# A change to a kernel

A Trainium2 kernel in raw Bass. Each change is traced through the code before it is run; then its result is given, and at the end why.

## The inputs

From the reference program:

~~~python
kernel_name = 'mk_xattn_ffn_d1_seqx_r8_8334b7'
~~~

The reference program's inputs, by name, type and shape:

~~~text
x: float32 [32, 56, 128]
ctx_1024: float32 [32, 1500, 128]
mask_Bx1xSxS2_ik1: int32 [32, 1, 56, 1500]
L0_xattn_Wq: float32 [128, 128]
L0_xattn_bq: float32 [128]
L0_xattn_Wk: float32 [128, 128]
L0_xattn_bk: float32 [128]
L0_xattn_Wv: float32 [128, 128]
L0_xattn_bv: float32 [128]
L0_xattn_Wo: float32 [128, 128]
L0_xattn_bo: float32 [128]
L0_ffn_w1: float32 [512, 128]
L0_ffn_w2: float32 [128, 512]
~~~

## The kernel

This version passes the check below. Parts that the changes do not touch are left out, as marked.

~~~python
from contextlib import ExitStack
import concourse.bass as bass
from concourse import mybir
F32 = mybir.dt.float32
F32R = mybir.dt.float32r
BF16 = mybir.dt.bfloat16
I32 = mybir.dt.int32
ALU = mybir.AluOpType
ACT = mybir.ActivationFunctionType
AX = mybir.AxisListType
B, SQ, D = 32, 56, 128
SK = 1500
H = 16
HD = D // H
FF = 4 * D
KC = 125
NC = SK // KC
SEG = 4 * KC
NSEG = SK // SEG
# ... lines 20 to 44 stand in the diff
        kind = word.rstrip("0123456789")
# ... lines 46 to 59 stand in the diff
    out = []
    for slot in base:
        if AHEAD.get(slot[0], 0) in ahead and slot[0] not in OF_PAIR and slot[0] not in ("rows", "hid"):
            out.append(slot)
        out += at.get(slot, [])
# ... lines 65 to 78 stand in the diff
    "last_odd": ahead_only(ODD, (-1, 0)),
    "tail": order("own D O rows0 rows1 H G hid0 hid1 hid2 hid3 U Y"),
}
PREVIOUS = {"lead": "open", "first_even": "lead", "first_odd": "first_even", "even": "odd", "odd": "even",
            "last_even": "odd", "last_odd": "last_even", "tail": "last_odd"}
# ... lines 84 to 90 stand in the diff
    return bank
BANK = {how: banks(FLAT[how]) for how in PASS}
def uses(how, bank):
    return sum(b == bank for b in BANK[how].values())
def fills_before(how, i, bank):
    first = sum(uses(h, bank) for h in ("open", "lead", "first_even", "first_odd"))
    body = uses("even", bank) + uses("odd", bank)
    if how in ("even", "odd"):
        return first + (i - 1) * body + (uses("even", bank) if how == "odd" else 0)
    order = ["open", "lead", "first_even", "first_odd", None, "last_even", "last_odd", "tail"]
    return sum((B // 2 - 2) * body if h is None else uses(h, bank) for h in order[:order.index(how)])
def before(how, slot):
    bank, at = BANK[how][slot], FLAT[how].index(slot)
# ... lines 104 to 110 left out
def xattn_ffn(nc, x, ctx_in, mask, wq, bq, wk, bk, wv, bv, wo, bo, w1, w2, out):
    es = ExitStack()
    with es:
        def sb(name, shape, dt=F32):
            return es.enter_context(nc.sbuf_tensor(name, shape, dt))
        def sem(name):
            return es.enter_context(nc.semaphore(name))
        ident = sb("ident", [128, 128])
        ident_bf = sb("ident_bf", [128, 128], BF16)
# ... lines 120 to 127 stand in the diff
        bv_sb = sb("bv_sb", [D, 1])
        wo_sb = sb("wo_sb", [D, D])
# ... lines 130 to 143 left out
        wtern_bf = sb("wtern_bf", [128, 2, FF], BF16)
        x_rows = sb("x_rows", [PAIR, NT, D])
# ... lines 146 to 173 stand in the diff
        attn = sb("attn", [128, 2, 2, SQ])
        row_n = sb("row_n", [PAIR, 1, D])
# ... lines 176 to 184 left out
        ps_s = es.enter_context(nc.psum_tensor("ps_s", [128, NS, 512], F32))
        ps_v = es.enter_context(nc.psum_tensor("ps_v", [128, 512], F32))
        ps_p = es.enter_context(nc.psum_tensor("ps_p", [128, NBANK, 512], F32))
        x_loaded = [sem("x_loaded0"), sem("x_loaded_rest")]
        wq_loaded = sem("wq_loaded")
# ... lines 190 to 193 left out
        ff_loaded = sem("ff_loaded")
        ctx_loaded = [sem("ctx_loaded0"), sem("ctx_loaded1")]
# ... lines 196 to 201 stand in the diff
        k_hi_ready = sem("k_hi_ready")
        k_lo_ready = sem("k_lo_ready")
        vals_ready = sem("vals_ready")
        mask_biased = sem("mask_biased")
        mask_summed = sem("mask_summed")
        some_found = sem("some_found")
# ... lines 208 to 216 stand in the diff
        shift_placed = [sem("shift_placed0"), sem("shift_placed1")]
        scores_ready = sem("scores_ready")
        exp_done = sem("exp_done")
        pv_done = sem("pv_done")
# ... lines 221 to 230 left out
        xn_copied = sem("xn_copied")
        q_copied = sem("q_copied")
# ... lines 233 to 248 left out
        def batch(i, off=0):
            return 2 * i + off, i + off // 2, off % 2
        def later(bt, n):
            b, k, p = bt
            return b + n, k + (p + n) // 2, (p + n) % 2
        def wait(e, semaphore, value):
            if not isinstance(value, int) or value > 0:
                e.wait_ge(semaphore, value)
        ctx_flat = ctx_in.rearrange("b k d -> (b k d)")
        mask_flat = mask.rearrange("b a q k -> (b a q k)")
# ... lines 259 to 272 left out
        def wait_bank_free(e, slot, how, st):
            last, ago = before(how, slot)
            if last is not None:
                e.wait_ge(left_bank[last[0]], number(last, later(st, -ago)))
        def wait_bank_full(e, slot, how, st):
            k = BANK[how][slot]
            turn = FLAT[how][:FLAT[how].index(slot) + 1]
            e.wait_ge(bank_full[k], fills_before(how, st[1], k) + sum(BANK[how][s] == k for s in turn))
        def steps(e, step):
            step(batch(0, 0), "first_even")
            step(batch(0, 1), "first_odd")
            with e.Fori(1, B // 2 - 1) as i:
                step(batch(i, 0), "even")
                step(batch(i, 1), "odd")
            step(batch(B // 2 - 1, 0), "last_even")
            step(batch(B // 2 - 1, 1), "last_odd")
# ... lines 289 to 325 stand in the diff
                if not isinstance(t, int):
                    at, added = sp.snap(at), sp.snap(added)
                sp.wait_ge(out_ready, added)
                src = x_flat[:, bass.ds(t * D if isinstance(t, int) else sp.snap(t * D), D)]
                sp.dma_start(out_flat[bass.ds(at, rows)].rearrange("(r d) -> r d", d=D), src).then_inc(stored, 16)
            def step(bt):
                b, k, p = bt
                loop = not isinstance(b, int)
                if loop or b + 3 < B:
                    load(later(bt, 3))
                if p == 1 and (loop or b > 1):
# ... lines 337 to 351 stand in the diff
            sp.dma_start(wv_sb[:], wv).then_inc(wv_loaded, 16)
            sp.dma_start(w1_sb[:], w1.rearrange("(a p) i -> p a i", p=128)).then_inc(ff_loaded, 16)
            sp.dma_start(w2_sb[:], w2).then_inc(ff_loaded, 16)
# ... lines 355 to 361 stand in the diff
                for g in range(4):
# ... lines 363 to 369 stand in the diff
                step(batch(i, 0))
                step(batch(i, 1))
            for off in range(4):
# ... lines 373 to 379 stand in the diff
        def _(pool):
            made = 0
            def put(ins):
                nonlocal made
                made += 1
                ins.then_inc(zeroed, 1)
                pool.wait_ge(zeroed, made)
            put(pool.memset(ident[:], 0.0))
            put(pool.affine_select(out=ident[:], in_=ident[:], compare_op=ALU.not_equal, fill=1.0,
                                   base=0, pattern=[[-1, 128]], channel_multiplier=1))
            put(pool.tensor_copy(ident_bf[:], ident[:]))
# ... lines 391 to 396 stand in the diff
                for base, mult in ((0, 1), (HD - 1, -1)):
                    put(pool.affine_select(out=part, in_=part, compare_op=ALU.is_ge, fill=0.0, base=base,
                                           pattern=[[-HD * mult, HH], [0, SQ]], channel_multiplier=mult))
            put(pool.memset(every_eight[:], 1.0))
            for base, mult in ((0, 1), (HD - 1, -1)):
                put(pool.affine_select(out=every_eight[:], in_=every_eight[:], compare_op=ALU.is_ge, fill=0.0,
                                       base=base, pattern=[[-HD * mult, 2 * HD]], channel_multiplier=mult))
            for a in range(2):
# ... lines 405 to 421 stand in the diff
                def put_q(ins):
# ... lines 423 to 447 stand in the diff
            pool.wait_ge(xn_ready, NGRP)
            pool.wait_ge(bo_folded, 1)
            bo_b = bo_sb[:].rearrange("p (a d) -> p a d", a=1).to_broadcast([PAIR, NT, D])
            pool.tensor_tensor(x_rows[:], x_rows[:], bo_b, ALU.add).then_inc(bo_added, 1)
# ... lines 452 to 457 left out
        def _(act):
            act.dma_start(ctx_sb[:, 0], ctx_flat[0:SK * D].rearrange("(c k d) -> k c d", k=KC, d=D))\
# ... lines 460 to 473 stand in the diff
                if kind not in "TKVXG":
                    return
                bank = ps_p[:, BANK[how][slot], :]
                wait_bank_full(act, slot, how, st)
                if kind == "T":
                    act.activation(ctx_t[:, p, n * SEG:(n + 1) * SEG], bank[:, 0:SEG], ACT.Copy)\
# ... lines 480 to 499 stand in the diff
                b, k, p = bt
# ... lines 501 to 507 stand in the diff
                act.activation(wtern[:, 0, :], w1_sb[:].rearrange("p a i -> p (a i)"), ACT.Abs,
                               accum_out=wsum[:, 0:1]).then_inc(wsum_ready, 1)
                act.activation(wtern[:, 1, :], w2_sb[:], ACT.Abs, accum_out=wsum[:, 1:2]).then_inc(wsum_ready, 1)
            def step(bt, how):
# ... lines 512 to 518 stand in the diff
                        sum_weights()
                    elif kind in BANKED:
# ... lines 521 to 527 left out
        def _(pe):
            pe.wait_ge(consts, 1)
            def fill(slot, how, st):
                kind, n = slot
                b, k, p = later(st, AHEAD.get(kind, 0))
                t = pair_of(st)
                bank = ps_p[:, BANK[how][slot], :]
# ... lines 535 to 541 stand in the diff
                if kind == "W":
                    pe.wait_ge(wtern_ready, n + 1)
                if kind == "V" and n == 0 and how == "lead":
# ... lines 545 to 565 left out
                if kind == "K":
                    pe.wait_ge(ctx_t_ready, NSEG * b + n + 1)
# ... lines 568 to 579 stand in the diff
                if kind == "T":
                    for c in range(4):
                        mm = pe.transpose(bank[:, c * KC:(c + 1) * KC], ctx_sb[:, p, 4 * n + c, :],
                                          ident[0:KC, 0:KC])
                elif kind == "K":
                    mm = pe.matmul(bank[:, 0:SEG], wk_sb[:], ctx_t[:, p, n * SEG:(n + 1) * SEG], start=True, stop=True)
                elif kind == "V":
                    for c in range(4):
                        at = (4 * n + c) * KC
# ... lines 589 to 617 stand in the diff
                    for a in range(4):
                        mm = pe.transpose(bank.bitcast(BF16)[:, a * D:(a + 1) * D],
                                          wtern_bf[:, n, a * D:(a + 1) * D], ident_bf[:])
                elif kind == "O":
                    for half in range(2):
                        mm = pe.matmul(bank[0:PAIR, 0:D], attn[:, half].rearrange("p b q -> p (b q)"),
                                       wo_rows[:, half, :], start=(half == 0), stop=(half == 1))
                elif kind == "D":
                    mm = pe.matmul(bank[:, 0:2 * SQ], den_of_row[:], pv_own[:].rearrange("p t q -> p (t q)"),
# ... lines 627 to 629 left out
                elif kind == "H":
                    mm = pe.transpose(bank.bitcast(BF16)[:, 0:PAIR], row_q[:], ident_bf[0:PAIR, 0:PAIR])
                elif kind == "G":
                    mm = pe.matmul(bank[0:PAIR, :], row_t[:], w1t[:], start=True, stop=True)
                elif kind == "U":
                    for a in range(FF // D):
                        mm = pe.transpose(bank.bitcast(BF16)[:, a * PAIR:(a + 1) * PAIR],
                                          hid_q[:, a * D:(a + 1) * D], ident_bf[0:PAIR, 0:PAIR])
                else:
                    for a in range(FF // D):
# ... lines 640 to 674 stand in the diff
                    wait(pe, pv_taken, b)
                pe.wait_ge(vals_ready, NSEG * b + n + 1)
                pe.wait_ge(exp_done, 2 * (NC * b + NG * (n + 1)))
                for c in range(NG * n, NG * (n + 1)):
# ... lines 679 to 692 stand in the diff
                        close_score(bt, n)
                    elif kind == "P":
# ... lines 695 to 702 left out
        def _(dve):
            def chain(semaphore, passed):
                count = 0
                def link(*linked):
                    nonlocal count
                    for ins in linked:
                        ins.then_inc(semaphore, 1)
# ... lines 710 to 727 left out
            def norm_group(g):
                dve.wait_ge(x_loaded[min(g, 1)], 16)
                if g > 1:
                    dve.wait_ge(xn_copied, g - 1)
# ... lines 732 to 735 left out
                ins.then_inc(xn_ready, 1)
# ... lines 737 to 761 left out
            def quantise_hidden(st, part):
# ... lines 763 to 767 left out
                def link(ins):
                    nonlocal hid_done
                    hid_done += 1
                    ins.then_inc(hid_step, 1)
# ... lines 772 to 778 left out
                elif part == 2:
                    dve.tensor_scalar(hid_stat[:, 4:5], hid_stat[:, 1:2], wscale[0:PAIR, 1:2], 1.0 / 127.0,
                                      ALU.mult, ALU.mult)
# ... lines 782 to 802 stand in the diff
                b, k, p = later(st, AHEAD.get(kind, 0))
                t = pair_of(st)
# ... lines 805 to 837 stand in the diff
                        .then_inc(wsum_taken, 1)
                    dve.wait_ge(wsum_taken, 1)
# ... lines 840 to 845 left out
                elif kind == "W":
                    wait_bank_full(dve, slot, how, st)
                    dst = (w1t[:], w2t[:].rearrange("p a o -> p (a o)"))[n]
                    dve.tensor_scalar(dst, bank.bitcast(BF16)[:, 0:FF], -1.0, None, ALU.max).then_inc(wt_copied, 1)
                elif kind == "D":
                    if p == 0:
                        wait(dve, x1_ready, k)
                    wait_bank_full(dve, slot, how, st)
                    dve.reciprocal(recip[:].rearrange("p t q -> p (t q)"), bank[:, 0:2 * SQ]).then_inc(norm_step, 1)
                    dve.wait_ge(norm_step, b + 1)
                    dve.tensor_tensor(attn[:, :, p, :], pv_own[:], recip[:], ALU.mult).then_inc(attn_ready, 1)
                elif kind == "B":
                    wait_bank_full(dve, slot, how, st)
                    dve.tensor_tensor(bo_sb[:], bank[0:PAIR, 0:D], bo_sb[:], ALU.add).then_inc(bo_folded, 1)
                elif kind == "O":
# ... lines 861 to 866 left out
                    dve.tensor_tensor(rows, bank[0:PAIR, 0:D], rows, ALU.add).then_inc(x1_ready, 1)
# ... lines 868 to 875 left out
                elif kind == "Y":
                    wait_bank_full(dve, slot, how, st)
                    if not isinstance(t, int):
                        rows = x_flat[:, bass.ds(t * D, D)]
                    else:
                        rows = x_rows[:, t, :]
                    dve.scalar_tensor_tensor(out=rows, in0=bank[0:PAIR, 0:D], scalar=hid_stat[:, 4:5], in1=rows,
                                             op0=ALU.mult, op1=ALU.add).then_inc(out_ready, 1)
# ... lines 884 to 890 stand in the diff
                dve.wait_ge(pv_done, NSEG * (b + 1))
                wait(dve, attn_ready, b)
                dve.tensor_scalar(pv_own[:], half[0], own_half[:, 0:1], None, ALU.mult).then_inc(pv_half, 1)
                dve.wait_ge(pv_half, b + 1)
                dve.scalar_tensor_tensor(out=pv_own[:], in0=half[1], scalar=own_half[:, 1:2], in1=pv_own[:],
                                         op0=ALU.mult, op1=ALU.add).then_inc(pv_taken, 1)
            def step(st, how):
                for slot in PASS[how]:
                    kind, n = slot
                    if kind == "own":
                        own_values(later(st, -1))
                    elif kind == "some":
                        find_some(later(st, 2))
# ... lines 904 to 910 stand in the diff
                        quantise_hidden(st, n)
                    elif kind == "norm":
                        norm_group(n)
# ... lines 914 to 920 stand in the diff
            step(batch(-1, 0), "open")
            step(batch(-1, 1), "lead")
            dve.wait_ge(wo_loaded, 16 * N_WO)
            dve.tensor_scalar(wo_bv[:], wo_sb[:], bv_sb[:, 0:1], None, ALU.mult).then_inc(wo_scaled, 1)
# ... lines 925 to 944 left out
    for i, (shape, dtype) in enumerate(_OUTS):
# ... lines 946 to 951 left out
~~~

## The check

Each version is built for the chip and then run in the instruction-level simulator with its race detector on. The run must end, and the outputs must be finite and agree with the reference within bounds. A version can fail by a data race, a semaphore race, a deadlock, NaN or inf, wrong values, a read of memory that it has not written, or a refusal by the build. The simulator fills memory that was never written with NaN and refuses most reads of bytes that still belong to an earlier tile.

## Change 1, to the kernel above

~~~diff
--- before.py
+++ after.py
@@ -20,25 +20,27 @@
 HH = H // 2
 HC = HH * SQ
 HR = HH * HD
-ONE = HR + SQ
 PAIR = 2 * SQ
-NBLK = H * SQ // 128
-MID = NBLK // 2
+SLOT = 64
+NPAIR = H // 2
+MROWS = SLOT + SQ
+NM = NPAIR * NSEG
 NV = H // 2
 VT = 4 * HD
 VH = 2 * HD
 NT = B * SQ // PAIR
+NGRP = 4
 BIG = float(2 ** 30)
+LOWEST = -3.0e38
 MAGIC = 1.5 * 2 ** 23
 EPS = 1e-5
 RSQRT_BITS = float(0x5F3759DF)
 AHEAD = {"T": 2, "K": 2, "F": 2, "V": 1, "M": 1, "R": 1, "D": -1,
          "k": 2, "sum": 2, "some": 2, "bias": 2, "neg": 1, "own": -1}
-NGRP = 4
 OF_PAIR = "OHGUY"
 BANKED = "TKFVMRDOHGUYXQZWB"
 TAKEN_BY_DVE = "kFMRQZWDBOHUY"
-COUNT = {"T": 3, "K": 3, "F": 1, "V": 3, "M": 21, "R": 1, "D": 1}
+COUNT = {"T": 3, "K": 3, "F": 1, "V": 3, "M": NM, "R": 1, "D": 1}
 def order(text):
     tokens = []
     for word in text.split():
@@ -46,14 +48,14 @@
         tokens.append((kind, int(word[len(kind):] or 0)))
     return tokens
 EVEN = order("""
-    own T0 s0 s1 s2 D0 f0 T1 f1 f2 M0 S3 M1 M2 S4 M3 M4 S5 S6 S7 M5 S8 sum M6 S9 M7 M8 O0 rows S10
-    T2 M9 S11 k0 K0 S12 M10 S13 P0 M11 S14 M12 S15 M13 M14 S16 some P1 M15 M16 M17 M18 S17 F0 S18 K1
-    M19 S19 S20 k1 M20 neg V0 K2 R0 S21 S22 k2 bias S23 V1 V2 rows1 P2
+    own s0 T0 T1 D0 f0 M0 M1 M2 M3 S1 V0 O0 S2 T2 M4 M5 M6 M7 S3 rows S4 K0 k0 M8 M9 M10 M11 S5 V1 bias0
+    P0 S6 sum some F0 M12 M13 M14 M15 S7 V2 S8 K1 k1 rows1 M16 M17 M18 M19 S9 P1 bias1 S10 M20 M21 M22 M23
+    S11 neg K2 k2 R0 bias2 P2
 """)
 ODD = order("""
-    s0 s1 own s2 T0 T1 f0 f1 M0 f2 M1 M2 M3 S3 H0 S4 S5 M4 S6 S7 M5 sum M6 M7 S8 S9 M8 T2 M9 K0 G0
-    S10 k0 M10 M11 P0 hid M12 hid1 S11 D0 S12 K1 M13 k1 S13 S14 M14 K2 hid2 S15 S16 hid3 M15 S17 S18
-    S19 k2 U0 M16 S20 S21 M17 S22 M18 M19 M20 neg P1 Y0 R0 S23 some bias V0 F0 V1 P2 V2
+    own s0 T0 T1 D0 f0 M0 M1 M2 M3 S1 V0 H0 S2 T2 M4 M5 M6 M7 S3 G0 S4 K0 k0 M8 M9 M10 M11 S5 V1 bias0 hid
+    P0 S6 sum some F0 hid1 M12 M13 M14 M15 S7 V2 hid2 S8 K1 k1 hid3 M16 M17 M18 M19 S9 U0 P1 bias1 S10 Y0 M20 M21 M22 M23
+    S11 neg K2 k2 R0 bias2 P2
 """)
 def with_more(base, more, ahead=(-1, 0, 1, 2)):
     at = {order(word)[0]: order(text) for word, text in more.items()}
@@ -65,14 +67,14 @@
     return out
 def ahead_only(base, ahead):
     return [slot for slot in base if AHEAD.get(slot[0], 0) in ahead]
-LEAD = "T0 T1 T2 " + " ".join(f"M{n}" for n in range(21)) + """ neg R sum some F K0 k0 K1 k1 K2 k2
-    V0 V1 V2 bias"""
+LEAD = "T0 T1 T2 " + " ".join(f"M{n}" for n in range(NM)) + """ neg R sum some F K0 k0 K1 k1 K2 k2
+    V0 V1 V2 bias0 bias1 bias2"""
 PASS = {
-    "open": order("T0 T1 T2 X0 Q0 Q1 sum some F K0 k0 K1 k1 K2 k2 bias"),
+    "open": order("T0 T1 T2 X0 Q0 K0 k0 K1 k1 K2 k2 sum some F bias0 bias1 bias2"),
     "lead": order(LEAD),
-    "first_even": with_more(EVEN, {"s1": "norm1", "S5": "X1 norm2", "S7": "Q2", "S9": "Q3 abs", "S11": "B", "k1": "X2", "S21": "Q4", "S23": "Q5",
-                             "M20": "Z"}, ahead=(0, 1, 2)),
-    "first_odd": with_more(ODD, {"s1": "norm3", "S5": "W0", "S7": "W1", "S11": "X3", "k1": "Q6", "S21": "Q7"}),
+    "first_even": with_more(EVEN, {"S1": "norm1", "S2": "X1 norm2", "S3": "Q1", "S4": "abs", "S5": "B", "K1": "X2", "S10": "Q2",
+                             "M23": "Z"}, ahead=(0, 1, 2)),
+    "first_odd": with_more(ODD, {"S1": "norm3", "S2": "W0", "S3": "W1", "S5": "X3", "K1": "Q3"}),
     "even": EVEN,
     "odd": ODD,
     "last_even": ahead_only(EVEN, (-1, 0, 1)),
@@ -84,7 +86,7 @@
 NBANK = 4
 NS = 3
 NG = 4
-NP = 6
+NP = NC
 FLAT = {how: [s for s in PASS[how] if s[0] in BANKED] for how in PASS}
 def banks(slots):
     bank = {s: (n - len(slots)) % NBANK for n, s in enumerate(slots)}
@@ -120,8 +122,8 @@
         ones_bf = sb("ones_bf", [128, 128], BF16)
         ones_f = sb("ones_f", [128, 128])
         head_of_row = sb("head_of_row", [128, HH, SQ])
-        wq_sb = sb("wq_sb", [D, 2, 2, HR])
-        bq_sb = sb("bq_sb", [D, 2])
+        wq_sb = sb("wq_sb", [D, D])
+        bq_sb = sb("bq_sb", [D, 1])
         wk_sb = sb("wk_sb", [D, D])
         bk_sb = sb("bk_sb", [D, 1])
         wv_sb = sb("wv_sb", [D, D])
@@ -146,28 +148,28 @@
         xn = sb("xn", [PAIR, 2, 4, D])
         xn_stat = sb("xn_stat", [PAIR, 12, 4])
         xnt = sb("xnt", [D, 2, 4 * PAIR])
-        q_dup = sb("q_dup", [128, 2, B * SQ])
+        q_all = sb("q_all", [D, B * SQ])
         ctx_sb = sb("ctx_sb", [KC, 2, NC, D])
         mask_sb = sb("mask_sb", [128, 2, SK], I32)
         ctx_t = sb("ctx_t", [D, 2, SK])
-        k_hi = sb("k_hi", [D, SK], F32R)
-        k_lo = sb("k_lo", [D, SK], F32R)
-        keys1 = sb("keys1", [128, 2, 2, SK], F32R)
-        keys2 = sb("keys2", [128, 2, 2, SK], F32R)
-        vals = sb("vals", [KC, NC, NV, 2, VH])
-        qry1 = sb("qry1", [128, 2, 2, HC], F32R)
-        qry2 = sb("qry2", [128, 2, 2, HC], F32R)
+        k_hi = sb("k_hi", [D, 2, SK], F32R)
+        k_lo = sb("k_lo", [D, 2, SK], F32R)
+        mask_bias = sb("mask_bias", [128, 2, SK], F32R)
+        vals = sb("vals", [KC, 2, NC, NV, 2, VH])
+        qry_hi = sb("qry_hi", [D, 2, HH, SLOT], F32R)
+        qry_lo = sb("qry_lo", [D, 2, HH, SQ], F32R)
+        own_query = sb("own_query", [128, 2, HH, SQ], F32R)
         mask_sum_junk = sb("mask_sum_junk", [128, SK], BF16)
         mask_sum = sb("mask_sum", [128, 1])
         some_key = sb("some_key", [128, 1])
         some_diag = sb("some_diag", [128, SQ], BF16)
-        q_flag = sb("q_flag", [128, 2, SQ])
-        q_hi = sb("q_hi", [HR, 2, SQ], F32R)
-        q_lohi = sb("q_lohi", [128, 2, SQ], F32R)
-        seg_max = sb("seg_max", [128, NBLK, NSEG])
-        neg_max = sb("neg_max", [128, NBLK])
-        qry_mid = sb("qry_mid", [128, 2, 2, 128], F32R)
-        shift = sb("shift", [NBLK, 128], F32R)
+        q_flag = sb("q_flag", [D, SQ])
+        q_hi = sb("q_hi", [D, SQ], F32R)
+        q_lo = sb("q_lo", [D, SQ], F32R)
+        max_junk = sb("max_junk", [128, NBANK, SEG], BF16)
+        seg_max = sb("seg_max", [128, NPAIR, NSEG])
+        neg_max = sb("neg_max", [128, NPAIR])
+        shift = sb("shift", [NPAIR, 2, SLOT], F32R)
         probs = sb("probs", [KC, NP, 2, HC])
         pv_own = sb("pv_own", [128, 2, SQ])
         recip = sb("recip", [128, 2, SQ])
@@ -196,6 +198,7 @@
         mask_loaded = [sem("mask_loaded0"), sem("mask_loaded1")]
         zeroed = sem("zeroed")
         consts = sem("consts")
+        mask_edge = sem("mask_edge")
         filled = sem("filled")
         bank_full = [sem(f"bank_full{k}") for k in range(NBANK)]
         ctx_t_ready = sem("ctx_t_ready")
@@ -208,9 +211,7 @@
         some_diag_ready = sem("some_diag_ready")
         q_flag_ready = sem("q_flag_ready")
         q_step = sem("q_step")
-        keys1_placed = [[sem(f"keys1_placed{p}_half{h}") for h in range(2)] for p in range(2)]
-        keys2_hi_placed = [sem("keys2_hi_placed0"), sem("keys2_hi_placed1")]
-        keys2_lo_placed = [sem("keys2_lo_placed0"), sem("keys2_lo_placed1")]
+        seg_begun = sem("seg_begun")
         seg_done = sem("seg_done")
         neg_max_ready = sem("neg_max_ready")
         shift_ready = sem("shift_ready")
@@ -289,37 +290,29 @@
         block = es.enter_context(nc.Block())
         @block.sync
         def _(sp):
-            def copy(dst, src):
-                return sp.dma_start(dst.bitcast(F32), src.bitcast(F32))
+            def load_mask(dst_b, p):
+                src = mask_flat[bass.ds(dst_b, SQ * SK)].rearrange("(q k) -> q k", k=SK)
+                for at in (0, SLOT):
+                    sp.dma_start(mask_sb[at:at + SQ, p, :], src).then_inc(mask_loaded[p], 16)
             def load(bt):
                 b, k, p = bt
                 at_ctx, at_mask = b * (SK * D), b * (SQ * SK)
-                turned, biased = NSEG * (b - 1), b - 1
+                turned, biased = NSEG * (b - 1), NSEG * (b - 1)
                 if not isinstance(b, int):
                     at_ctx, at_mask = sp.snap(at_ctx), sp.snap(at_mask)
-                    turned, biased = sp.snap(turned), sp.snap(biased)
+                    turned = biased = sp.snap(turned)
                 wait(sp, ctx_t_ready, turned)
                 src = ctx_flat[bass.ds(at_ctx, SK * D)].rearrange("(c k d) -> k c d", k=KC, d=D)
                 sp.dma_start(ctx_sb[:, p], src).then_inc(ctx_loaded[p], 16)
                 wait(sp, mask_biased, biased)
-                src = mask_flat[bass.ds(at_mask, SQ * SK)].rearrange("(q k) -> q k", k=SK)
-                sp.dma_start(mask_sb[HR:ONE, p, :], src).then_inc(mask_loaded[p], 16)
-            def place_keys(bt):
-                b, k, p = bt
-                sp.wait_ge(k_lo_ready, NSEG * (b + 1))
-                wait(sp, scores_ready, 2 * NC * b - 2 * NC)
+                load_mask(at_mask, p)
+            def place_shift(bt):
+                b, k, p = bt
+                sp.wait_ge(shift_ready, b + 1)
                 for h in range(2):
-                    copy(keys1[0:HR, p, h, :], k_hi[HR * h:HR * (h + 1), :]).then_inc(keys1_placed[p][h], 16)
-                sp.wait_ge(mask_biased, b + 1)
-                copy(keys1[HR:ONE, p, 1, :], keys1[HR:ONE, p, 0, :]).then_inc(keys1_placed[p][1], 16)
-                for h in range(2):
-                    copy(keys2[0:HR, p, h, :], k_hi[HR * h:HR * (h + 1), :]).then_inc(keys2_hi_placed[p], 16)
-                for h in range(2):
-                    copy(keys2[HR:128, p, h, :], k_lo[HR * h:HR * (h + 1), :]).then_inc(keys2_lo_placed[p], 16)
-            def place_shift(bt):
-                b, k, p = bt
-                sp.wait_ge(shift_ready, b + 1)
-                sp.dma_start(qry1[ONE:ONE + 1, p, :, :].bitcast(F32), shift[:].bitcast(F32)).then_inc(shift_placed[p], 16)
+                    row = SLOT * h + SQ
+                    sp.dma_start(own_query[row:row + 1, p, :, :].bitcast(F32),
+                                 shift[4 * h:4 * (h + 1), :, 0:SQ].bitcast(F32)).then_inc(shift_placed[p], 16)
             def store(bt):
                 t, rows = pair_of(bt), PAIR * D
                 at, added = t * rows, t + 1
@@ -337,15 +330,12 @@
                     store(bt)
                 if loop or b + 1 < B:
                     place_shift(later(bt, 1))
-                if loop or b + 2 < B:
-                    place_keys(later(bt, 2))
             x_groups = x_v.rearrange("t p d -> p t d")
             sp.dma_start(x_rows[:, 0:4], x_groups[:, 0:4]).then_inc(x_loaded[0], 16)
-            for d in range(2):
-                sp.dma_start(wq_sb[:, :, d, :], wq.rearrange("k (h n) -> k h n", h=2)).then_inc(wq_loaded, 16)
-                for h in range(2):
-                    sp.dma_start(bq_sb[HR * d:HR * (d + 1), h:h + 1],
-                                 bq[HR * h:HR * (h + 1)].rearrange("(p a) -> p a", a=1)).then_inc(wq_loaded, 16)
+            sp.dma_start(wq_sb[:], wq).then_inc(wq_loaded, 16)
+            sp.dma_start(bq_sb[:], bq.rearrange("(p a) -> p a", a=1)).then_inc(wq_loaded, 16)
+            sp.wait_ge(mask_edge, 2)
+            load_mask(0, 0)
             sp.wait_ge(ctx_loaded[0], 16)
             load(batch(0, 1))
             sp.dma_start(x_rows[:, 4:NT], x_groups[:, 4:NT]).then_inc(x_loaded[1], 16)
@@ -355,7 +345,6 @@
             sp.dma_start(wo_sb[:], wo).then_inc(wo_loaded, 16)
             sp.dma_start(bv_sb[:], bv.rearrange("(p a) -> p a", a=1)).then_inc(wo_loaded, 16)
             sp.dma_start(bo_sb[:], bo.rearrange("(a d) -> a d", a=1).to_broadcast([PAIR, D])).then_inc(wo_loaded, 16)
-            place_keys(batch(0, 0))
             load(batch(0, 2))
             sp.wait_ge(halves_known, 1)
             for t in range(2):
@@ -363,7 +352,6 @@
                     at = VH * (4 * t + g)
                     sp.dma_start(wo_rows[VT * g:VT * g + VH, t, :], wo[at:at + VH, :]).then_inc(wo_rows_loaded, 16)
             place_shift(batch(0, 0))
-            place_keys(batch(0, 1))
             step(batch(0, 0))
             step(batch(0, 1))
             with sp.Fori(1, B // 2 - 2) as i:
@@ -373,7 +361,7 @@
                 step(batch(B // 2 - 2, off))
             store(batch(B // 2, 1))
             sp.wait_ge(stored, 16 * NT)
-        N_WQ = 6
+        N_WQ = 2
         N_WO = 3
         N_WO_ROWS = 8
         @block.gpsimd
@@ -391,6 +379,9 @@
             put(pool.memset(ones_f[:], 1.0))
             pool.tensor_copy(ones_bf[:], ones_f[:]).then_inc(consts, 1)
             pool.wait_ge(consts, 1)
+            for n, at in enumerate((32, 96)):
+                pool.memset(mask_sb[at:at + 32, :, :], 0).then_inc(mask_edge, 1)
+                pool.wait_ge(mask_edge, n + 1)
             put(pool.memset(head_of_row[:], 1.0))
             for d in range(2):
                 part = head_of_row[HR * d:HR * (d + 1)]
@@ -405,17 +396,12 @@
                 put(pool.tensor_copy(den_of_row[:].rearrange("p (g a r) -> p g a r", g=4, a=2)[:, :, a, :],
                                      ident[:].rearrange("p (g a r) -> p g a r", g=4, a=2)[:, :, 1, :]))
             pool.memset(wo_rows[:], 0.0).then_inc(halves_known, 1)
-            put(pool.memset(qry_mid[:].bitcast(F32), 0.0))
-            for p in range(2):
-                for h in range(2):
-                    src = ident[HR:ONE, HR:ONE].rearrange("p (a q) -> p a q", a=1).to_broadcast([SQ, HH, SQ])
-                    put(pool.tensor_copy(qry1[HR:ONE, p, h, :].rearrange("p (a q) -> p a q", a=HH), src))
-                for h in range(2):
-                    ins = pool.memset(keys1[96:128, p, h, :].bitcast(F32), 1.0)
-                    if h == 0:
-                        put(ins)
-                ins.then_inc(filled, 1)
-                pool.wait_ge(filled, p + 1)
+            put(pool.memset(qry_hi[:].bitcast(F32), 0.0))
+            for at in (0, SLOT):
+                src = ident[at:at + SQ, at:at + SQ].rearrange("p (a q) -> p a q", a=1).to_broadcast([SQ, HH, SQ])
+                for p in range(2):
+                    pool.tensor_copy(own_query[at:at + SQ, p, :, :], src).then_inc(filled, 1)
+                    pool.wait_ge(filled, 2 * (at // SLOT) + p + 1)
             def q_blocks(bt):
                 b, k, p = bt
                 n = 0
@@ -423,25 +409,15 @@
                     nonlocal n
                     n += 1
                     ins.then_inc(q_step, 1)
-                    pool.wait_ge(q_step, 12 * b + n)
+                    pool.wait_ge(q_step, 4 * b + n)
                 def heads_of(ap):
-                    return ap.bitcast(F32).rearrange("p (a q) -> p a q", a=1).to_broadcast([ap.shape[0], HH, SQ])
+                    return ap.bitcast(F32).rearrange("p (a q) -> p a q", a=1).to_broadcast([D, HH, SQ])
                 pool.wait_ge(q_flag_ready, b + 1)
-                for h in range(2):
-                    for dst, at in ((q_hi, slice(0, HR)), (q_lohi, slice(HR, 128))):
-                        put_q(pool.tensor_tensor(dst[at, h, :], q_flag[at, h, :], ones_f[at, 0:SQ], ALU.mult))
-                    put_q(pool.tensor_tensor(q_lohi[0:HR, h, :], q_flag[0:HR, h, :], q_hi[:, h, :].bitcast(F32),
-                                             ALU.subtract))
-                wait(pool, scores_ready, 2 * NC * (b - 1))
-                for h in range(2):
-                    put_q(pool.tensor_tensor(qry1[0:HR, p, h, :].rearrange("p (a q) -> p a q", a=HH),
-                                             head_of_row[0:HR], heads_of(q_hi[:, h, :]), ALU.mult))
-                    cols = slice(128 * MID, HC) if h == 0 else slice(0, 128 * (MID + 1) - HC)
-                    put_q(pool.tensor_tensor(qry_mid[0:ONE, p, h, 64 * h:64 * (h + 1)],
-                                             qry1[0:ONE, p, h, cols].bitcast(F32), ones_f[0:ONE, 0:64], ALU.mult))
-                for h in range(2):
-                    put_q(pool.tensor_tensor(qry2[:, p, h, :].rearrange("p (a q) -> p a q", a=HH),
-                                             head_of_row[:], heads_of(q_lohi[:, h, :]), ALU.mult))
+                put_q(pool.tensor_tensor(q_hi[:], q_flag[:], ones_f[:, 0:SQ], ALU.mult))
+                put_q(pool.tensor_tensor(q_lo[:], q_flag[:], q_hi[:].bitcast(F32), ALU.subtract))
+                wait(pool, scores_ready, NC * (b - 1))
+                put_q(pool.tensor_tensor(qry_hi[:, p, :, 0:SQ], head_of_row[:], heads_of(q_hi[:]), ALU.mult))
+                put_q(pool.tensor_tensor(qry_lo[:, p, :, :], head_of_row[:], heads_of(q_lo[:]), ALU.mult))
             q_blocks(batch(0, 0))
             q_blocks(batch(0, 1))
             q_blocks(batch(0, 2))
@@ -460,14 +436,12 @@
                 .then_inc(ctx_loaded[0], 16)
             act.dma_start(wk_sb[:], wk).then_inc(wk_loaded, 16)
             act.dma_start(bk_sb[:], bk.rearrange("(p a) -> p a", a=1)).then_inc(wk_loaded, 16)
-            act.dma_start(mask_sb[HR:ONE, 0, :], mask_flat[0:SQ * SK].rearrange("(q k) -> q k", k=SK))\
-                .then_inc(mask_loaded[0], 16)
             def sum_mask(bt):
                 b, k, p = bt
-                act.wait_ge(mask_loaded[p], 16 * (k + 1))
+                act.wait_ge(mask_loaded[p], 32 * (k + 1))
                 wait(act, some_found, b)
-                act.activation(mask_sum_junk[HR:ONE, :], mask_sb[HR:ONE, p, :], ACT.Abs,
-                               accum_out=mask_sum[HR:ONE, :]).then_inc(mask_summed, 1)
+                act.activation(mask_sum_junk[0:SQ, :], mask_sb[0:SQ, p, :], ACT.Abs,
+                               accum_out=mask_sum[0:SQ, :]).then_inc(mask_summed, 1)
             def take(slot, how, st):
                 kind, n = slot
                 b, k, p = later(st, AHEAD.get(kind, 0))
@@ -480,20 +454,17 @@
                         .then_inc(ctx_t_ready, 1)
                 elif kind == "X":
                     if n >= 2:
-                        act.wait_ge(q_copied, 2 * n - 2)
+                        act.wait_ge(q_copied, n - 1)
                     act.activation(xnt[:, n % 2, :], bank[:, 0:4 * PAIR], ACT.Copy).then_inc(xn_copied, 1)
                 elif kind == "G":
                     act.activation(gelu, bank[0:PAIR, :], ACT.Gelu, scale=row_stat[:, 13:14]).then_inc(gelu_done, 1)
                 elif kind == "K":
-                    if n == 0:
-                        wait(act, keys1_placed[1 - p][0], 16 * (k + p))
-                        wait(act, keys1_placed[1 - p][1], 32 * (k + p))
-                        wait(act, keys2_hi_placed[1 - p], 32 * (k + p))
-                    act.activation(k_hi[:, n * SEG:(n + 1) * SEG], bank[:, 0:SEG], ACT.Identity,
+                    wait(act, scores_ready, NC * (b - 2) + NG * (n + 1))
+                    act.activation(k_hi[:, p, n * SEG:(n + 1) * SEG], bank[:, 0:SEG], ACT.Identity,
                                    bias=bk_sb[:, 0:1]).then_inc(k_hi_ready, 1)
                 else:
-                    wait(act, pv_done, NSEG * (b - 1) + n + 1)
-                    act.activation(vals[:, 4 * n:4 * n + 4, :, 0, :].rearrange("p c v r -> p (c v) r"),
+                    wait(act, pv_done, NSEG * (b - 2) + n + 1)
+                    act.activation(vals[:, p, 4 * n:4 * n + 4, :, 0, :].rearrange("p c v r -> p (c v) r"),
                                    bank[0:KC, :].rearrange("p (v r) -> p v r", r=VH), ACT.Copy)\
                         .then_inc(vals_ready, 1)
             def exp(bt, j):
@@ -501,7 +472,7 @@
                 c, h = divmod(j, 2)
                 if h == 0:
                     wait(act, pv_done, NSEG * b + (c - NP) // NG + 1)
-                act.wait_ge(scores_ready, 2 * NC * b + j + 1)
+                act.wait_ge(scores_ready, NC * b + c + 1)
                 act.activation(probs[:, c % NP, h], ps_s[0:KC, j % NS, 0:HC], ACT.Exp).then_inc(exp_done, 1)
             def sum_weights():
                 act.wait_ge(ff_loaded, 32)
@@ -512,7 +483,8 @@
                 for slot in PASS[how]:
                     kind, n = slot
                     if kind in ("S", "f"):
-                        exp(bt, n)
+                        exp(bt, 2 * n)
+                        exp(bt, 2 * n + 1)
                     elif kind == "sum":
                         sum_mask(later(bt, 2))
                     elif kind == "abs":
@@ -535,7 +507,7 @@
                 if kind == "X":
                     pe.wait_ge(xn_ready, n + 1)
                 if kind == "Q":
-                    pe.wait_ge(xn_copied, n // 2 + 1)
+                    pe.wait_ge(xn_copied, n + 1)
                     pe.wait_ge(wq_loaded, 16 * N_WQ)
                 if kind == "Z":
                     pe.wait_ge(wsum_ready, 2)
@@ -568,12 +540,9 @@
                 if kind == "F":
                     pe.wait_ge(some_diag_ready, b + 1)
                 if kind == "M" and n == 0:
-                    pe.wait_ge(mask_biased, b + 1)
-                    pe.wait_ge(keys1_placed[p][0], 16 * (k + 1))
-                    pe.wait_ge(q_step, 12 * b + 7)
-                if kind == "M" and n == MID * NSEG:
-                    pe.wait_ge(keys1_placed[p][1], 32 * (k + 1))
-                    pe.wait_ge(q_step, 12 * b + 10)
+                    pe.wait_ge(q_step, 4 * b + 3)
+                if kind == "M" and n % NPAIR == 0:
+                    pe.wait_ge(k_hi_ready, NSEG * b + n // NPAIR + 1)
                 if kind == "R":
                     pe.wait_ge(neg_max_ready, b + 1)
                 wait_bank_free(pe, slot, how, st)
@@ -589,29 +558,21 @@
                         mm = pe.matmul(bank[0:KC, c * D:(c + 1) * D], ctx_t[:, p, at:at + KC], wv_sb[:],
                                        start=True, stop=True)
                 elif kind == "F":
-                    mm = pe.matmul(bank[:, 0:SQ], ones_bf[HR:ONE, :], some_diag[HR:ONE, :], start=True, stop=True)
+                    mm = pe.matmul(bank[:, 0:SQ], ones_bf[0:SQ, :], some_diag[0:SQ, :], start=True, stop=True)
                 elif kind == "M":
-                    m, s = divmod(n, NSEG)
-                    at = slice(s * SEG, (s + 1) * SEG)
-                    if m == MID:
-                        mm = pe.matmul(bank[:, 0:SEG], qry_mid[0:ONE, p, 0, :], keys1[0:ONE, p, 0, at],
-                                       start=True, stop=False)
-                        mm = pe.matmul(bank[:, 0:SEG], qry_mid[0:ONE, p, 1, :], keys1[0:ONE, p, 1, at],
-                                       start=False, stop=True)
-                    else:
-                        h = m // (MID + 1)
-                        cols = slice(128 * m - HC * h, 128 * (m + 1) - HC * h)
-                        mm = pe.matmul(bank[:, 0:SEG], qry1[0:ONE, p, h, cols], keys1[0:ONE, p, h, at],
-                                       start=True, stop=True)
+                    s, j = divmod(n, NPAIR)
+                    r, g = divmod(j, 4)
+                    rows, a = slice(32 * g, 32 * (g + 1)), 4 * (g % 2) + 2 * r
+                    mm = pe.matmul(bank[0:MROWS, 0:SEG],
+                                   qry_hi[rows, p, a:a + 2, :].rearrange("p a q -> p (a q)")[:, 0:MROWS],
+                                   k_hi[rows, p, s * SEG:(s + 1) * SEG], start=True, stop=True)
                 elif kind == "R":
-                    mm = pe.transpose(bank[0:NBLK, 0:128], neg_max[:], ident[:])
+                    mm = pe.transpose(bank[0:NPAIR, 0:MROWS], neg_max[0:MROWS, :], ident[0:MROWS, 0:MROWS])
                 elif kind == "X":
                     for r in range(4):
                         mm = pe.transpose(bank[:, r * PAIR:(r + 1) * PAIR], xn[:, n % 2, r, :], ident[0:PAIR, 0:PAIR])
                 elif kind == "Q":
-                    g, h = divmod(n, 2)
-                    mm = pe.matmul(bank[:, 0:4 * PAIR], wq_sb[:, h].rearrange("p a n -> p (a n)"),
-                                   xnt[:, g % 2, :], start=True, stop=True)
+                    mm = pe.matmul(bank[:, 0:4 * PAIR], wq_sb[:], xnt[:, n % 2, :], start=True, stop=True)
                 elif kind == "Z":
                     mm = pe.matmul(bank[:, 0:2], ones_f[:], wsum[:], start=True, stop=True)
                 elif kind == "W":
@@ -640,35 +601,37 @@
                         mm = pe.matmul(bank[0:PAIR, 0:D], hid_t[:, a, :], w2t[:, a, :],
                                        start=(a == 0), stop=(a == FF // D - 1))
                 mm.then_inc(bank_full[BANK[how][slot]], 1)
-            def first_pass(bt, c, h, start):
-                b, k, p = bt
-                return pe.matmul(ps_s[0:KC, (2 * c + h) % NS, 0:HC], keys1[0:ONE + 1, p, h, c * KC:(c + 1) * KC],
-                                 qry1[0:ONE + 1, p, h, :], start=start, stop=not start)
-            def second_pass(bt, c, h, start):
-                b, k, p = bt
-                return pe.matmul(ps_s[0:KC, (2 * c + h) % NS, 0:HC], keys2[:, p, h, c * KC:(c + 1) * KC],
-                                 qry2[:, p, h, :], start=start, stop=not start)
-            def score(bt, j):
-                b, k, p = bt
-                c, h = divmod(j, 2)
-                wait(pe, exp_done, 2 * NC * b + j - NS + 1)
-                first_pass(bt, c, h, True)
-                second_pass(bt, c, h, False).then_inc(scores_ready, 1)
-            def open_score(bt, j):
-                b, k, p = bt
-                c, h = divmod(j, 2)
-                if j == 0:
-                    pe.wait_ge(keys2_hi_placed[p], 32 * (k + 1))
-                    pe.wait_ge(keys2_lo_placed[p], 32 * (k + 1))
-                    pe.wait_ge(q_step, 12 * (b + 1))
-                wait(pe, exp_done, 2 * NC * b + j - NS + 1)
-                second_pass(bt, c, h, True)
-            def close_score(bt, j):
-                b, k, p = bt
-                c, h = divmod(j, 2)
-                if j == 0:
-                    pe.wait_ge(shift_placed[p], 16 * (k + 1))
-                first_pass(bt, c, h, False).then_inc(scores_ready, 1)
+            def score(bt, c, first, last):
+                b, k, p = bt
+                at = slice(c * KC, (c + 1) * KC)
+                hi, lo, bias = k_hi[:, p, at], k_lo[:, p, at], mask_bias[:, p, at]
+                q_hi_of, q_lo_of = qry_hi[:, p, :, 0:SQ], qry_lo[:, p, :, :]
+                products = [(hi, q_hi_of, HR), (lo, q_hi_of, HR), (hi, q_lo_of, HR),
+                            (bias, own_query[:, p, :, :], SQ + 1)]
+                for n in range(first, last):
+                    key, query, rows = products[n]
+                    for h in range(2):
+                        part = slice(SLOT * h, SLOT * h + rows)
+                        mm = pe.matmul(ps_s[0:KC, (2 * c + h) % NS, 0:HC].rearrange("k (a q) -> k a q", a=HH),
+                                       key[part, :], query[part], start=(n == 0), stop=(n == 3))
+                return mm
+            def open_score(bt, c):
+                b, k, p = bt
+                if c == 0:
+                    pe.wait_ge(q_step, 4 * (b + 1))
+                if c % NG == 0:
+                    pe.wait_ge(k_lo_ready, NSEG * b + c // NG + 1)
+                wait(pe, exp_done, 2 * (NC * b + c) - 1)
+                score(bt, c, 0, 3)
+            def close_score(bt, c):
+                b, k, p = bt
+                if c == 0:
+                    pe.wait_ge(shift_placed[p], 32 * (k + 1))
+                if c == 0 and isinstance(b, int) and b < 2:
+                    pe.wait_ge(filled, 4)
+                if c % NG == 0:
+                    pe.wait_ge(mask_biased, NSEG * b + c // NG + 1)
+                score(bt, c, 3, 4).then_inc(scores_ready, 1)
             def values(bt, n):
                 b, k, p = bt
                 if n == 0:
@@ -679,14 +642,15 @@
                     for t in range(NV):
                         r, col = 32 * (t % 4), PAIR * (t // 4)
                         src = probs[:, c % NP].rearrange("p h n -> p (h n)")[:, t * PAIR:(t + 1) * PAIR]
-                        mm = pe.matmul(ps_v[r:r + VT, col:col + PAIR], vals[:, c, t].rearrange("p a r -> p (a r)"), src,
+                        mm = pe.matmul(ps_v[r:r + VT, col:col + PAIR], vals[:, p, c, t].rearrange("p a r -> p (a r)"), src,
                                        start=(c == 0 and t < 4), stop=(c == NC - 1), skip_group_check=True)
                 mm.then_inc(pv_done, 1)
             def step(bt, how):
                 for slot in PASS[how]:
                     kind, n = slot
                     if kind == "S":
-                        score(bt, n)
+                        open_score(bt, n)
+                        close_score(bt, n)
                     elif kind == "s":
                         open_score(bt, n)
                     elif kind == "f":
@@ -782,21 +746,23 @@
                     link(dve.tensor_scalar(hid_scaled, gelu, hid_stat[:, 3:4], MAGIC, ALU.mult, ALU.add))
                 else:
                     dve.tensor_scalar(hid_q[:], hid_scaled, MAGIC, None, ALU.subtract).then_inc(hid_q_ready, 1)
-            def bias_mask(bt):
-                b, k, p = bt
-                dve.wait_ge(mask_loaded[p], 16 * (k + 1))
-                if isinstance(b, int) and b < 2:
-                    dve.wait_ge(filled, b + 1)
-                wait(dve, scores_ready, 2 * NC * (b - 1))
-                dve.tensor_scalar(keys1[HR:ONE, p, 0, :], mask_sb[HR:ONE, p, :], 0.0, -BIG,
+            def bias_mask(bt, n):
+                b, k, p = bt
+                at = slice(n * SEG, (n + 1) * SEG)
+                if n == 0:
+                    dve.wait_ge(mask_loaded[p], 32 * (k + 1))
+                    if isinstance(b, int) and b < 2:
+                        dve.wait_ge(mask_edge, 2)
+                wait(dve, scores_ready, NC * (b - 2) + NG * (n + 1))
+                dve.tensor_scalar(mask_bias[0:MROWS + 1, p, at], mask_sb[0:MROWS + 1, p, at], 0.0, -BIG,
                                   ALU.is_equal, ALU.mult).then_inc(mask_biased, 1)
             def find_some(bt):
                 b, k, p = bt
                 dve.wait_ge(mask_summed, b + 1)
-                dve.tensor_scalar(some_key[HR:ONE, :], mask_sum[HR:ONE, :], 0.5, None, ALU.is_gt)\
+                dve.tensor_scalar(some_key[0:SQ, :], mask_sum[0:SQ, :], 0.5, None, ALU.is_gt)\
                     .then_inc(some_found, 1)
                 dve.wait_ge(some_found, b + 1)
-                dve.tensor_scalar(some_diag[HR:ONE, :], ident[HR:ONE, HR:ONE], some_key[HR:ONE, 0:1], None, ALU.mult)\
+                dve.tensor_scalar(some_diag[0:SQ, :], ident[0:SQ, 0:SQ], some_key[0:SQ, 0:1], None, ALU.mult)\
                     .then_inc(some_diag_ready, 1)
             def take(slot, how, st):
                 kind, n = slot
@@ -805,33 +771,35 @@
                 bank = ps_p[:, BANK[how]["K" if kind == "k" else kind, n], :]
                 if kind == "k":
                     dve.wait_ge(k_hi_ready, NSEG * b + n + 1)
-                    if n == 0:
-                        wait(dve, keys2_lo_placed[1 - p], 32 * (k + p))
                     at = slice(n * SEG, (n + 1) * SEG)
-                    dve.scalar_tensor_tensor(out=k_lo[:, at], in0=bank[:, 0:SEG], scalar=bk_sb[:, 0:1],
-                                             in1=k_hi[:, at].bitcast(F32), op0=ALU.add, op1=ALU.subtract)\
+                    dve.scalar_tensor_tensor(out=k_lo[:, p, at], in0=bank[:, 0:SEG], scalar=bk_sb[:, 0:1],
+                                             in1=k_hi[:, p, at].bitcast(F32), op0=ALU.add, op1=ALU.subtract)\
                         .then_inc(k_lo_ready, 1)
                 elif kind == "F":
                     wait_bank_full(dve, slot, how, st)
-                    wait(dve, q_step, 12 * b - 6)
-                    for h in range(2):
-                        ins = dve.tensor_tensor(q_flag[:, h, :], q_dup[:, h, bass.ds(b * SQ, SQ)], bank[:, 0:SQ],
-                                                ALU.mult)
-                    ins.then_inc(q_flag_ready, 1)
+                    wait(dve, q_step, 4 * b - 2)
+                    dve.tensor_tensor(q_flag[:], q_all[:, bass.ds(b * SQ, SQ)], bank[:, 0:SQ], ALU.mult)\
+                        .then_inc(q_flag_ready, 1)
                 elif kind == "M":
-                    m, s = divmod(n, NSEG)
-                    wait_bank_full(dve, slot, how, st)
-                    dve.tensor_reduce(seg_max[:, m, s:s + 1], bank[:, 0:SEG], AX.X, ALU.max)\
+                    s, j = divmod(n, NPAIR)
+                    r, g = divmod(j, 4)
+                    if j == 0:
+                        dve.wait_ge(mask_biased, NSEG * b + s + 1)
+                    wait_bank_full(dve, slot, how, st)
+                    dve.sem_inc(seg_begun, 1)
+                    dve.tensor_tensor_reduce(max_junk[0:MROWS, BANK[how][slot], :], bank[0:MROWS, 0:SEG],
+                                             mask_bias[0:MROWS, p, s * SEG:(s + 1) * SEG].bitcast(F32), 1.0, LOWEST,
+                                             ALU.add, ALU.max, seg_max[0:MROWS, 2 * g + r, s:s + 1])\
                         .then_inc(seg_done, 1)
                 elif kind == "R":
                     wait_bank_full(dve, slot, how, st)
-                    wait(dve, shift_placed[1 - p], 16 * (k + p))
-                    dve.tensor_copy(shift[:], bank[0:NBLK, 0:128]).then_inc(shift_ready, 1)
+                    wait(dve, shift_placed[1 - p], 32 * (k + p))
+                    dve.tensor_scalar(shift[:].rearrange("j s q -> j (s q)")[:, 0:MROWS], bank[0:NPAIR, 0:MROWS],
+                                      -1.0 / BIG, None, ALU.mult).then_inc(shift_ready, 1)
                 elif kind == "Q":
-                    g, h = divmod(n, 2)
-                    wait_bank_full(dve, slot, how, st)
-                    dve.tensor_scalar(q_dup[:, h, g * 4 * PAIR:(g + 1) * 4 * PAIR], bank[:, 0:4 * PAIR],
-                                      bq_sb[:, h:h + 1], float(HD) ** -0.5, ALU.add, ALU.mult).then_inc(q_copied, 1)
+                    wait_bank_full(dve, slot, how, st)
+                    dve.tensor_scalar(q_all[:, n * 4 * PAIR:(n + 1) * 4 * PAIR], bank[:, 0:4 * PAIR],
+                                      bq_sb[:, 0:1], float(HD) ** -0.5, ALU.add, ALU.mult).then_inc(q_copied, 1)
                 elif kind == "Z":
                     wait_bank_full(dve, slot, how, st)
                     dve.tensor_scalar(wscale[:], bank[:, 0:2], 1.0 / (D * FF), EPS, ALU.mult, ALU.max)\
@@ -884,7 +852,8 @@
             def turn_max(bt):
                 b, k, p = bt
                 dve.wait_ge(seg_done, COUNT["M"] * (b + 1))
-                dve.tensor_reduce(neg_max[:], seg_max[:], AX.X, ALU.max, negate=True).then_inc(neg_max_ready, 1)
+                dve.tensor_reduce(neg_max[0:MROWS], seg_max[0:MROWS], AX.X, ALU.max, negate=True)\
+                    .then_inc(neg_max_ready, 1)
             def own_values(bt):
                 b, k, p = bt
                 half = [ps_v[:, 0:2 * PAIR].rearrange("p (t j q) -> p t j q", t=2, j=2)[:, :, j, :] for j in range(2)]
@@ -904,7 +873,7 @@
                     elif kind == "neg":
                         turn_max(later(st, 1))
                     elif kind == "bias":
-                        bias_mask(later(st, 2))
+                        bias_mask(later(st, 2), n)
                     elif kind == "rows":
                         quantise_rows(st, n)
                     elif kind == "hid":
@@ -914,7 +883,8 @@
                     elif kind in TAKEN_BY_DVE:
                         take(slot, how, st)
             norm_group(0)
-            dve.memset(vals[:].rearrange("k c v a r -> k (c v) a r")[:, :, 1, :], 1.0)
+            for p in range(2):
+                dve.memset(vals[:, p].rearrange("k c v a r -> k (c v) a r")[:, :, 1, :], 1.0)
             dve.wait_ge(wq_loaded, 16 * N_WQ)
             dve.wait_ge(wk_loaded, 32)
             dve.wait_ge(consts, 1)
~~~

### Trace

1. The hunks in order.
- Constants: `SLOT=64`, `NPAIR=8`, `MROWS=120`, `NM=24`, `LOWEST`; `COUNT["M"]` goes 21 to 24.
- Orders: EVEN, ODD, LEAD, open and first passes rewritten; `bias` splits into `bias0..2`; S counts chunks (12), not halves (24); Q goes from 8 slots to 4; `NP` 6 to 12.
- Buffers: `wq_sb`, `bq_sb`, `q_all` lose duplication; `k_hi`, `k_lo`, `vals` get two slots; keys1/2 and qry1/2/mid give way to `mask_bias`, `qry_hi`, `qry_lo`, `own_query`; `max_junk` is new; `shift` is [8,2,64].
- Semaphores: `mask_edge`, `seg_begun` in; keys placed ones out.
- SP: the mask is loaded twice (partitions 0, 64), `place_keys` is gone, `place_shift` uses two DMAs.
- Pool: edge memsets, `own_query` fills, q_blocks of 4 steps.
- ACT: K, V, exp waits. PE: M, Q, score. DVE: bias_mask, F, M, R, Q, turn_max, vals memset.

2. Space. Added per partition: k_hi/k_lo 12000, mask_bias 12000, vals 12288, probs 21504, the three query buffers 11264, max_junk 4000, small 16: 73072. Removed: keys 48000, qry1/2 14336, q_dup 7168, qry_mid 2048, wq 512, q_flag/q_hi/q_lohi 672, bq 4: 72740. The net is about +332 bytes. Other allocations are omitted, so no total can be formed.

3. Do M operands address the right heads? For j, `r, g = divmod(j, 4)`, rows 32g..32g+31 hold heads 4g..4g+3, and `a = 4*(g%2)+2r`. j=5: r=1, g=1, rows 32..63, a=6,7, heads 6 and 7; the result goes to column 2g+r=3, and 2*3=6 agrees. j=7: g=3, rows 96..127, heads 14, 15, column 7. Key and query slices share partitions. Output partitions are 0..55 and 64..119; 56..63 are products with padding, zeroed by `put(pool.memset(qry_hi...))` before any `q_step`. The slice is 128 columns cut to 120, one bank of 500 fp32.

4. Different row tiles in one PSUM bank? The Trainium skill's PSUM page says such writes collide if concurrent. M0..M3 take four consecutive banks, and each reuse passes `wait_bank_free`. In score, h=0 uses rows 0..63 and bank 2c%3, h=1 rows 64..127 and bank (2c+1)%3. Chunk c+1 with h=1 returns to bank 2c%3 from the other row tile. Its gate is `exp_done >= 2*(12b+c+1)-1`, so exp j=2c is complete, itself after `scores_ready` of c. For c the needed predecessor j=2c-2 gives count 2c-1, exactly the wait. Within one chunk each bank sees one row tile, and four products accumulate with start only at n=0. Closed.

5. Are the mask rows written? Pool zeroes 32..63 and 96..127; SP waits `mask_edge` 2, then writes 0..55 and 64..119. The first DMA and `load(batch(0,1))` follow that wait. `mask_bias[0:121]` reads partitions 56..63 and 120, all zero, giving -BIG. DVE waits 32*(k+1), both DMAs, and `mask_edge` for b<2. Slot reload for b waits NSEG*(b-1), i.e. all three bias pieces of b-2. ACT also reads the mask: bias2 follows `some` in EVEN, ODD, open and LEAD, and `some` waits `mask_summed`. Closed.

6. The shift value. `turn_max` gives -max; R multiplies by -1/BIG; row 56 of mask_bias is -BIG, so the product is -max. A fully masked row has q zero, max -BIG, shift -1: -BIG+BIG=0, exp 1, uniform. Transposed row j holds heads 2j, 2j+1, and `shift[4*h:4*(h+1), :, 0:SQ]` yields heads 8h..8h+7 in order. The destination [1,8,56] and source [4,2,56] hold 448 elements each in the same row-major order. The unwritten tail of shift (columns 120..127) is outside 0:SQ. seg_max, neg_max and the transpose use 0:120 only.

7. shift reuse: p=0 waits 32*k on slot 1, p=1 waits 32*(k+1) on slot 0; both cover batch b-1. own_query row 56 or 120 for batch b is rewritten after `shift_ready` b+1, which follows PE's R in pass b-1, after all scores of b-2. The skill's TensorE page says matmuls complete in program order. Pool fills are gated by `filled` 4; rows do not overlap.

8. Key slots. K for batch b, segment n waits `12*(b-2)+4*(n+1)`. In pass 0, K0 of batch 2 waits 4, after S3; K1 waits 8, printed after S8; K2 waits 12, after S11. Open and lead values are at most 0 and are skipped. M of b-2 precedes its scores on PE. k_lo follows `k_hi_ready`, inheriting that wait. open_score waits k_lo per segment. mask_bias writes use the same count: bias0 after S5, bias1 after S9, bias2 after S11. The two-slot buffers never lose a live segment.

9. q_step. Four steps per batch: M waits 4b+3 (qry_hi), open waits 4(b+1). F waits 4b-2, the q_lo step of b-1, so q_flag is free. Pool waits NC*(b-1), scores of b-2. F of batch 3 needs 10, met by q_blocks(2) steps that precede its scores wait. No cycle.

10. probs and vals. With NP=12, c=0 waits 3b-2, c=4 waits 3b-1, c=8 waits 3b: exactly the same segment of b-1. P0 follows S5, P1 S9, P2 S11, and all exps needed are earlier on ACT. V of batch b waits NSEG*(b-2)+n+1, the user of that slot. The ones are memset for both p.

11. DVE M. `tensor_tensor_reduce` takes one PSUM input and one SBUF input, both starting at 0, so neither the two-PSUM rule nor the quadrant hang applies. The output is bf16 in SBUF, the maximum fp32. Could max_junk be rewritten unordered? Its index is the bank, and the same bank refills only after PE waits the earlier `seg_done`. mask_biased is waited at j==0. `seg_begun` is incremented and never waited in the printed lines; a sequencer increment there signals no data. The Trainium skill does not say whether any builder check dislikes a bf16 elementwise output here; the operation reduced is max, not a sum.

12. Deadlock walk. Open: T, X0, Q0, K/k, then sum, some, F, bias; K2 follows T2. SP needs batch 0 bias (3) for load 2, and lead needs only batch 1, already issued. place_shift(0) needs R of lead; close c=0 needs it next. In pass b, `s0` waits exp_done 24b-1 from the previous pass; f0 closes it; ACT takes both exps at f0. Later S1 waits 24b+1. ODD has D, H, G, hid0..3, U, Y in dependency order; Y precedes R, so SP's store does not hold place_shift in a cycle.

13. The first-pass insertions. Keys S1, S2, S3, S4, S5, K1, S10, M23 all exist. X2 waits q_copied 1, X3 waits 2; Q1, Q2, Q3 wait xn_copied 2, 3, 4. norm2 waits 1, norm3 waits 2. Q group n covers 448 columns, eight batches; batch 8 is reached long after Q1. Weights semaphores: wq has two DMAs, N_WQ=2.

14. No fault was established. The riskiest new access is the cross-row-tile reuse of ps_s, closed by `wait(pe, exp_done, 2 * (NC * b + c) - 1)`. What remains is builder acceptance of the new reduce and of 32- and 64-row float32r tiles, plus the unseen SBUF total. The forecast is a pass.

Verdict before the run: it passes the check (chance of passing: 79 in 100).

### Result

The version passed the check. It also gave the right result on a Trainium2 chip.

## Why change 1 passed

A near version failed with a data race:

~~~text
RaceCondition: Single-core race (core 0)
WRITE(max_junk) without proper synchronization with prior op WRITE(max_junk) which is DVE instruction #37, but this WRITE is only synchronized with DVE instructions through #34.
Prior Instruction I-3442 : DVE TENSOR_TENSOR_REDUCE_ADD_MAX out=[dt.bfloat16@max_junk_set:[[500, 120], [1, 500]], dt.float32@seg_max_set:[[24, 120], [1, 1]]] in=[dt.float32@ps_p_set:[[2048, 120], [1, 500]], dt.float32@mask_bias_set:[[3000, 120], [1, 500]], -300000000000000000000000000000000000000, 1] isa_opcode=174 verify=True op_name=TENSOR_TENSOR_REDUCE_ADD_MAX rd1_en=True subdim=0 shape=CustomDveShape.TTSS imm2=0.0 row=1 perf_max=0 stateful=False 
[cut]
~~~

From that version to this one:

~~~diff
--- before.py
+++ after.py
@@ -55,6 +55,6 @@
 ODD = order("""
     own s0 T0 T1 D0 f0 M0 M1 M2 M3 S1 V0 H0 S2 T2 M4 M5 M6 M7 S3 G0 S4 K0 k0 M8 M9 M10 M11 S5 V1 bias0 hid
-    P0 S6 sum some F0 hid1 M12 M13 M14 M15 S7 V2 hid2 S8 K1 k1 hid3 M16 M17 M18 M19 S9 P1 U0 bias1 S10 M20 M21 M22 M23
-    S11 neg K2 k2 R0 Y0 bias2 P2
+    P0 S6 sum some F0 hid1 M12 M13 M14 M15 S7 V2 hid2 S8 K1 k1 hid3 M16 M17 M18 M19 S9 U0 P1 bias1 S10 Y0 M20 M21 M22 M23
+    S11 neg K2 k2 R0 bias2 P2
 """)
 def with_more(base, more, ahead=(-1, 0, 1, 2)):
@@ -167,5 +167,5 @@
         q_hi = sb("q_hi", [D, SQ], F32R)
         q_lo = sb("q_lo", [D, SQ], F32R)
-        max_junk = sb("max_junk", [128, SEG], BF16)
+        max_junk = sb("max_junk", [128, NBANK, SEG], BF16)
         seg_max = sb("seg_max", [128, NPAIR, NSEG])
         neg_max = sb("neg_max", [128, NPAIR])
@@ -788,5 +788,5 @@
                     wait_bank_full(dve, slot, how, st)
                     dve.sem_inc(seg_begun, 1)
-                    dve.tensor_tensor_reduce(max_junk[0:MROWS, :], bank[0:MROWS, 0:SEG],
+                    dve.tensor_tensor_reduce(max_junk[0:MROWS, BANK[how][slot], :], bank[0:MROWS, 0:SEG],
                                              mask_bias[0:MROWS, p, s * SEG:(s + 1) * SEG].bitcast(F32), 1.0, LOWEST,
                                              ALU.add, ALU.max, seg_max[0:MROWS, 2 * g + r, s:s + 1])\
~~~

The place most likely to break is the discarded elementwise output of the new `tensor_tensor_reduce`. M0 to M3 run back to back on DVE, and each writes `max_junk`. The passing version writes `max_junk[0:MROWS, BANK[how][slot], :]`, with `NBANK` = 4 slices. A slice is rewritten only when its PSUM bank has been refilled. PE calls `wait_bank_free` before filling, and DVE then waits in `wait_bank_full`, so the earlier reduce on that bank has completed. The mapping inside `left_bank` is left out, so this chain is read from the calls that are printed.

The near version had one [128, SEG] buffer. Its message names two writes of `max_junk`: the prior one is DVE instruction #37, and synchronisation reaches only #34. That fits bank waits not reaching the reduce just before; this reading of the numbering is likely. The diff also moves `Y0`, `U0` and `P1`, but those moves do not separate two adjacent reduces. Splitting them from the buffer change was not run.

The deciding rule comes from the message: a DVE write over an earlier DVE write needs a synchronised completion, not queue order alone. The skill's Vector page shows same-engine hazards for read-after-write and measures none for this write pair.

The trace in hindsight. The forecast was right. Step 11 decided it: it asked whether `max_junk` could be rewritten unordered and closed it by bank reuse, which is where the near version raced. That close rests on the left-out body of `left_bank`.

Step 2's count holds: `seg_max` grows from 84 to 96 bytes and `neg_max` from 28 to 32, which is its "small 16", and the net is +332 bytes.

The pass settles the doubts left in step 14 for this build: the bf16 output of the reduce, the 32- and 64-row float32r tiles, and the unseen SBUF total.

To carry over. When a new back-to-back DVE reduce has a throwaway output, check that scratch buffer for write-after-write too: give it as many slices as the synchronisation distance, here one per PSUM bank, and index it by the bank whose refill wait proves completion.
